# A change to a kernel

A Trainium2 kernel in raw Bass. Each change is traced through the code before it is run; then its result is given, and at the end why.

## The inputs

The reference program's inputs, by name, type and shape:

~~~text
x: float32 [10000, 768]
src: int32 [2500]
dst: int32 [2500]
L0_gnn_W1: float32 [768, 768]
L0_gnn_att_src1: float32 [768]
L0_gnn_att_dst1: float32 [768]
L0_gnn_b1: float32 [768]
L0_gnn_W2: float32 [768, 768]
L0_gnn_att_src2: float32 [768]
L0_gnn_att_dst2: float32 [768]
L0_gnn_b2: float32 [768]
L1_gnn_W1: float32 [768, 768]
L1_gnn_b1: float32 [768]
L1_gnn_W2: float32 [768, 768]
L1_gnn_b2: float32 [768]
~~~

## The kernel

This version passes the check below. Parts that the changes do not touch are left out, as marked.

~~~python
from contextlib import ExitStack
import concourse.bass as bass
from concourse import mybir
P = 128
F32 = mybir.dt.float32
F16 = mybir.dt.float16
I32 = mybir.dt.int32
ALU = mybir.AluOpType
ACT = mybir.ActivationFunctionType
AX_X = mybir.AxisListType.X
RMAX = bass.bass_isa.ReduceOp.max
NEG_SLOPE = 0.2
EPS = 1e-5
TINY = 1e-30
FAR = 1e30
EXPONENT = 0x7F800000
UP = 2.0 ** 12
UP_LN = 2.0 ** 10
class Tile:
    def __init__(self, g, layer, pos, mixed=False, chain=False):
# ... lines 21 to 32 stand in the diff
        seq.append(Tile(len(seq), *what, **more))
        return seq[-1]
    def part(name, layer, first, pairs, sources):
        begin[name] = len(seq)
        open_, a, b = [], 0, 0
        while a < pairs or b < len(sources) or open_:
            if open_ and len(seq) - open_[0].g >= APART:
                one = open_.pop(0)
                one.then = put(4, one.pos, chain=True)
                one.then.of = one
            elif a < pairs and b >= min(4, len(sources)) and (b == len(sources) or a * (len(sources) - 8) <= (b - 4) * pairs):
# ... lines 44 to 48 left out
    begin["1"] = 0
    for pos in range(NT):
        put(1, pos)
    begin["2"] = len(seq)
    for pos in range(FREE):
        put(2, pos)
    begin["2m"] = len(seq)
    for pos in range(FREE, NT):
        put(2, pos, mixed=True)
    part("3", 3, 0, chains[0], range(PURE, FREE))
    begin["3m"] = len(seq)
    for pos in range(FREE, NT):
        put(3, pos, mixed=True)
    part("4", 4, chains[0], chains[1], range(PURE, FREE))
    begin["4m"] = len(seq)
    for pos in range(FREE, NT):
        put(4, pos, mixed=True)
    part("5", 4, chains[0] + chains[1], PURE - chains[0] - chains[1], ())
    begin["end"] = len(seq)
    return seq, begin
def number_tiles(seq):
    n = dict.fromkeys(("ln", "top", "k", "li", "x", "c", "r"), 0)
# ... lines 71 to 74 left out
    for t in seq:
        if t.layer in (1, 3):
            t.ln = n["ln"]
            n["ln"] += 1
        else:
            t.top = n["top"]
            n["top"] += 1
# ... lines 82 to 84 left out
        if t.crossed:
            t.xn = next_of("crossed") - 1
# ... lines 87 to 90 left out
        elif t.loaded:
# ... lines 92 to 120 left out
def wait(e, sem, value):
    if value > 0:
        e.wait_ge(sem, value)
def build(nc, x, src, dst, weight, att_src, att_dst, bias, out):
    N, D = x.shape
    E = src.shape[0]
    KC = D // P
    HALF = D // 2
    NT = -(-N // P)
# ... lines 130 to 133 left out
    assert ER * EC == E and EC * P == -(-E // P) * P
    EP = EC * P
    SLOTS = P - 1
    ET = EC
    assert ET * SLOTS >= E and (ET - 1) * SLOTS < E
    PAD = NP - 1
    assert PAD >= N
    FREE = (NP - E - 1) // P
    PURE = (NP - 2 * E - 1) // P
# ... lines 143 to 145 left out
    assert NP * EP <= 2 ** 25
    rank_at = {2 + (5 * c) // 3: c for c in range(EC)}
    RANKED = max(rank_at) + 2
    COUNTED = RANKED + 1
    TURNED = COUNTED + 4
    ORDER = TURNED + 4
    EACH = 4
# ... lines 153 to 158 stand in the diff
    GATS = (1, 2)
    T, begin = order_of_tiles(NT, PURE, FREE, CHAINS)
    totals = number_tiles(T)
    G = len(T)
    def tile(w, k):
        return T[w + k] if 0 <= w + k < G else None
    rows_at = {(t.layer, t.pos): t for t in T}
    EDGES = {1: begin["2"] + 2, 2: begin["3"] + 2}
# ... lines 167 to 173 stand in the diff
                j, r = divmod(w - b, 2)
                return layer, (j if j < ET else None), (j - 1 if r == 0 and j > 0 else None), r == 0
        return None
    def rows_of(layer):
        return [max([t.row_count for t in T if t.layer == layer and t.stored and t.slot == s] + [0]) * 16 for s in range(2)]
    FROM = {1: 0, 2: PURE, 3: PURE, 4: PURE}
    table = {n: nc.dram_tensor(f"rows_{n}", [ROWS - FROM[n] * P, D], F32).ap() for n in (1, 2, 3, 4)}
    pure_rows = nc.dram_tensor("pure_rows", [PURE * P, D], F32).ap()
# ... lines 182 to 187 left out
    with ctx:
        def sb(name, shape, dt=F32):
            return ctx.enter_context(nc.sbuf_tensor(name, shape, dt))
        def sem(name):
            return ctx.enter_context(nc.semaphore(name))
        w_hi = [sb(f"w_hi{s}", [P, KC, D], F16) for s in range(2)]
        w_lo = [sb(f"w_lo{s}", [P, KC, D], F16) for s in range(2)]
        w_raw = sb("w_raw", [P, KC * D])
        w_of = {1: 0, 2: 1, 3: 0, 4: 1}
        w_scale = sb("w_scale", [P, 4, 4])
        w_top = sb("w_top", [P, 4, KC])
# ... lines 199 to 202 left out
        z_hi = [sb(f"z_hi{s}", [P, KC, P], F16) for s in range(2)]
        z_lo = [sb(f"z_lo{s}", [P, KC, P], F16) for s in range(2)]
        row_out = [sb(f"row_out{s}", [P, D]) for s in range(2)]
        x1_keep = [sb(f"x1_keep{s}", [P, D]) for s in range(KEEP)]
        z_cross = [b[:, :].bitcast(F16).rearrange("p (c q) -> p c q", q=P) for b in x1_keep]
        res = [sb(f"res{s}", [P, D + 1]) for s in range(3)]
        z_half = [b[:, 0:D].bitcast(F16) for b in res]
        x_rows_in = row_in + row_x
        bn = [sb(f"bn{s}", [P, 12]) for s in range(2)]
        mv = [sb(f"mv{s}", [P, 2]) for s in range(4)]
        veps = [sb(f"veps{s}", [P, 1]) for s in range(4)]
        rstd = [sb(f"rstd{s}", [P, 1]) for s in range(4)]
        nmr = [sb(f"nmr{s}", [P, 1]) for s in range(4)]
        top = [sb(f"top{s}", [P, 1]) for s in range(4)]
        topc = [sb(f"topc{s}", [P, 1]) for s in range(4)]
        shrink = [sb(f"shrink{s}", [P, 1]) for s in range(4)]
        grow = [sb(f"grow{s}", [P, 1]) for s in range(4)]
        bias_bc = {n: sb(f"bias_bc{n}", [P, D]) for n in (1, 2, 3, 4)}
        atts_bc = sb("atts_bc", [P, D])
        attd_bc = sb("attd_bc", [P, D])
        ident = sb("ident", [P, P])
        ones = sb("ones", [P, P])
        upper = sb("upper", [P, P])
        half_neg = sb("half_neg", [P, 1])
# ... lines 227 to 238 left out
        e_f = sb("e_f", [P, 7, EC])
        e_rank = sb("e_rank", [P, 4, EC])
        edge_mem = sb("edge_mem", [P, 6 * D + 2])
        onehot = edge_mem[:, 0:5 * P].bitcast(F16).rearrange("p (k c) -> p k c", k=2)
# ... lines 243 to 249 stand in the diff
        dst_both = sb("dst_both", [P, 2, ET])
        dst_in, dst_of = dst_both[:, 0, :], dst_both[:, 1, :]
        flag_cnt = sb("flag_cnt", [P, 3, NT])
        scan = [sb(f"scan{s}", [P, 3, NT]) for s in range(3)]
# ... lines 254 to 263 left out
        dinv_grow = sb("dinv_grow", [P, 2, NT])
        eg = [edge_mem[:, s * (D + 1):(s + 1) * (D + 1)] for s in range(2)]
        eh = [edge_mem[:, 2 + (2 + s) * D:2 + (3 + s) * D] for s in range(2)]
        pos_src = sb("pos_src", [P, ET], I32)
        pos_dst = sb("pos_dst", [P, ET], I32)
        pos_base = sb("pos_base", [P, ET], I32)
        e_tmp = edge_mem[:, 2 + 4 * D:2 + 5 * D]
# ... lines 271 to 276 stand in the diff
        dots = sb("dots", [P, 3])
        score = sb("score", [P, 2])
        lrelu = sb("lrelu", [P, 2])
        e_max = [sb(f"e_max{s}", [P, 1]) for s in range(2)]
# ... lines 281 to 292 left out
        e_small = ps_e[:, 1, HALF:HALF + P]
        sort_ps = ps_e[:, 0, 0:4 * ET]
        count_ps = ps_e[:, 1, 0:NT]
        begins_ps = ps_e[:, 1, NT:2 * NT]
# ... lines 297 to 303 stand in the diff
        setup_step = sem("setup_step")
        w_loaded = [sem(f"w_loaded{c}") for c in range(KC)]
        w_max = sem("w_max")
        w_max_all = sem("w_max_all")
# ... lines 308 to 314 left out
        half_ready = sem("half_ready")
        rest_ready = sem("rest_ready")
        half_crossed = [sem(f"half_crossed{s}") for s in range(KEEP)]
        rest_crossed = [sem(f"rest_crossed{s}") for s in range(KEEP)]
# ... lines 319 to 324 left out
        mean_var = sem("mean_var")
# ... lines 326 to 331 left out
        grow_ready = sem("grow_ready")
        z_ready = sem("z_ready")
# ... lines 334 to 336 left out
        h_ready = sem("h_ready")
        row_ready = sem("row_ready")
# ... lines 339 to 379 left out
        e_stored = sem("e_stored")
# ... lines 381 to 393 left out
        def input_of(t):
            if t.layer == 1:
                return x_rows_in[t.in_slot]
            if t.layer == 3 and t.chain:
                return x1_keep[t.c % KEEP]
            return pre[t.slot]
        def table_tile(layer, pos):
            rows, at = (table[layer], pos - FROM[layer]) if pos >= FROM[layer] else (pure_rows, pos)
            return rows[at * P:(at + 1) * P, :]
        def rows_free(e, t):
            ago = next((p for p in reversed(T[:t.g]) if p.loaded and p.in_slot == t.in_slot), None)
            if ago is not None:
                if ago.layer == 1:
                    x_read(e, ago)
                else:
                    e.wait_ge(in_used, ago.k + 1)
        def x_read(e, t):
            if t.crossed:
                e.wait_ge(half_ready, t.xn + 1)
            else:
                e.wait_ge(z_ready, t.g + 1)
        def z_free(e, t):
            if t.g >= 2:
                ago = T[t.g - 2]
                if ago.crossed:
                    e.wait_ge(rest_ready, ago.xn + 1)
                else:
                    e.wait_ge(z_turned, ago.tn + 1)
        @block.sync
        def _(sp):
            def load_w(layer, c):
                if layer > 1 and c == 0:
                    sp.wait_ge(w_ready, (layer - 1) * KC)
                sp.dma_start(w_part(c), weight[layer][c * P:(c + 1) * P, :]).then_inc(w_loaded[c], 16)
            def row_of(v):
                return bass.AP(v.tensor, v.offset, [[0, P], [1, v.shape[0]]])
            def load_x(t):
                rows = LAST if t.pos == NT - 1 else P
                rows_free(sp, t)
                sp.dma_start(x_rows_in[t.in_slot][0:rows, :], x[t.pos * P:t.pos * P + rows, :]).then_inc(x_loaded[t.in_slot], 16)
            def cross_half(t):
                s = t.xn % KEEP
                sp.wait_ge(half_ready, t.xn + 1)
                if t.xn >= KEEP:
                    sp.wait_ge(h_ready, t.g - KEEP + 1)
                sp.dma_start_transpose(z_cross[s][:, 0:KC, :], z_half[t.xn % 3][:, 0:D]).then_inc(half_crossed[s], 16)
            def cross_rest(t):
                s = t.xn % KEEP
                sp.wait_ge(rest_ready, t.xn + 1)
                sp.dma_start_transpose(z_cross[s][:, KC:2 * KC, :], z_half[t.xn % 3][:, D:2 * D]).then_inc(rest_crossed[s], 16)
            def load(t):
                rows_free(sp, t)
                of = rows_at[(t.layer - 1, t.pos)]
                sp.wait_ge(row_stored[of.slot], of.row_count * 16)
                sp.dma_start(row_in[t.in_slot][:, :], table_tile(t.layer - 1, t.pos)).then_inc(sp_loaded[t.in_slot], 16)
            def store(t):
                sp.wait_ge(row_ready, t.g + 1)
                sp.dma_start(table_tile(t.layer, t.pos), row_out[t.slot][:, :]).then_inc(row_stored[t.slot], 16)
            def load_x1(t):
                of = rows_at[(3, t.pos)]
                sp.wait_ge(x1_stored[of.slot], of.x1_count * 16)
                wait(sp, res_stored[t.res_slot], t.res_before * 16)
                wait(sp, base_stored[t.res_slot], t.base_before * 16)
                sp.dma_start(res[t.res_slot][:, 0:D], x1_rows[t.pos * P:(t.pos + 1) * P, :]).then_inc(x1_loaded[t.res_slot], 16)
            def store_x1(t):
                sp.wait_ge(x1_ready, t.x + 1)
                sp.dma_start(x1_rows[t.pos * P:(t.pos + 1) * P, :], pre[t.slot][:, :]).then_inc(x1_stored[t.slot], 16)
            def edge_store(layer, h, j):
# ... lines 462 to 464 left out
                    sp.wait_ge(edge_done, h + 3)
                sp.dma_start(table_tile(layer, NT + j), e_out[:, :]).then_inc(e_stored, 16)
            def window(w):
                t = tile(w, 4)
# ... lines 469 to 475 stand in the diff
                    store(t)
                t = tile(w, 2)
                if t and t.crossed:
                    cross_rest(t)
                t = tile(w, 3)
                if t and t.crossed:
# ... lines 482 to 489 left out
                if t and t.layer == 4 and t.mixed:
                    sp.wait_ge(res_ready, t.r + 1)
                    sp.dma_start(base_rows[(t.pos - FREE) * P:(t.pos - FREE + 1) * P, :], res[t.res_slot][:, :]).then_inc(base_stored[t.res_slot], 16)
# ... lines 493 to 497 left out
                    j = plain_at[w - 1]
                    edge_store(3, j + 2 * ET, j)
            def load_graph():
                sp.wait_ge(graph_padded, 1)
# ... lines 502 to 510 stand in the diff
                sp.dma_start(atts_bc[:, :], row_of(att_src[layer])).then_inc(atts_loaded, 16)
                sp.dma_start(attd_bc[:, :], row_of(att_dst[layer])).then_inc(atts_loaded, 16)
            def store_positions():
                sp.wait_ge(pos_ready, 1)
# ... lines 515 to 528 left out
            sp.sem_inc(e_stored, 16)
            for w in range(-4, G + 1):
                if w == -2:
                    for c in range(KC):
                        load_w(1, c)
                    load_graph()
                if w >= 9 and w % 2 == 1 and w < 9 + 2 * KC:
                    load_w(2, (w - 9) // 2)
                if w == COUNTED + 1:
                    store_dst()
                if COUNTED + 3 <= w < COUNTED + 7:
                    load_masks(w - COUNTED - 3)
                if w == TURNED + 2:
# ... lines 542 to 552 stand in the diff
                    for c in range(KC):
                        load_w(4, c)
                window(w)
            for s in range(3):
                sp.wait_ge(res_stored[s], totals[("res", s)] * 16)
# ... lines 558 to 560 left out
        def _(pool):
            def gather(to, idx, rows, done):
                pool.indirect_dma_start(out=to, out_offset=None, in_=rows,
                                        in_offset=bass.IndirectOffsetOnAxis(ap=idx, axis=0)).then_inc(done, 16)
            def scatter(rows, idx, frm, done, limit=None):
                more = {} if limit is None else dict(bounds_check=limit, oob_is_err=False)
                pool.indirect_dma_start(out=rows, out_offset=bass.IndirectOffsetOnAxis(ap=idx, axis=0),
                                        in_=frm, in_offset=None, **more).then_inc(done, 16)
            def norm_factors(t):
                s, k = t.slot4, t.ln
                pool.wait_ge(mean_var, k + 1)
                nc.gpsimd.tensor_scalar(veps[s][:, :], mv[s][:, 1:2], EPS, UP_LN ** -2, ALU.add, ALU.mult).then_inc(var_eps, 1)
                pool.wait_ge(var_eps, k + 1)
                nc.gpsimd.tensor_tensor(rstd[s][:, :], veps[s][:, :], half_neg[:, :], ALU.pow).then_inc(rstd_done, 1)
                pool.wait_ge(rstd_done, k + 1)
                nc.gpsimd.tensor_scalar(nmr[s][:, :], mv[s][:, 0:1], rstd[s][:, 0:1], -1.0, ALU.mult, ALU.mult).then_inc(norm_ready, 1)
            def load(t):
                if t.by_pool:
                    if t.mixed and t.pos == FREE:
                        pool.wait_ge(e_stored, 16 * ((t.layer - 1) * ET + 1))
                    rows_free(pool, t)
                    rows = ROWS if t.mixed else NP
                    if t.layer == 2 and t.pos < 6:
                        ahead = t.pos + 2 + -(-2 * E // P)
                        rows = ahead * P
                        for s in range(2):
                            pool.wait_ge(row_stored[s], (ahead + 1 - s) // 2 * 16)
                    elif t.layer == 2 and t.pos == 6:
                        rows_complete(1)
                    idx = perm if not t.mixed else perm_agg if t.layer == 2 else pos_agg
                    gather(row_in[t.in_slot][:, :], idx[:, t.pos:t.pos + 1], table[t.layer - 1][0:rows - FROM[t.layer - 1] * P, :], pool_loaded[t.in_slot])
                if t.layer == 3:
                    ago = next((p for p in reversed(T[:t.g]) if p.layer == 3 and (t.x - p.x) == 2), None)
                    if ago is not None:
                        pool.wait_ge(in_used, ago.k + 1)
                    gather(row_x[t.x % 2][:, :], perm_x[:, t.pos:t.pos + 1], x, x_ready[t.x % 2])
# ... lines 597 to 599 left out
            def store_result(t):
                pool.wait_ge(res_ready, t.r + 1)
                scatter(out, perm_out[:, t.pos:t.pos + 1], res[t.res_slot][:, 0:D], res_stored[t.res_slot], N - 1)
# ... lines 603 to 620 left out
            def plain_rows_free():
                rows_complete(3)
                pool.wait_ge(edge_done, 2 * ET + 2)
                pool.wait_ge(w_ready, 4 * KC)
# ... lines 625 to 629 left out
                pool.wait_ge(edge_done, 3 * ET + 2)
            def last_store(j):
                s = j % 2
                pool.wait_ge(edge_done, j + (3 * ET + 3))
                wait(pool, f_stored[1 - s], (j + 1) // 2 * 16)
# ... lines 635 to 641 stand in the diff
                    store_result(t)
                if gat := gat_of(w):
                    layer, j, _, first = gat
                    if first and j is not None and j + 1 < ET:
                        edge_rows(layer, j + 1)
                for layer, at in ((3, plain_at), (4, last_at)):
                    if w in at and 4 <= at[w] + 3 < ET:
                        sum_rows(layer, at[w] + 3)
                    for k in range(2):
                        if w == min(at) - 2 + k:
                            if k == 0:
                                (plain_rows_free if layer == 3 else last_rows_free)()
                            sum_rows(layer, 2 * k)
                            sum_rows(layer, 2 * k + 1)
                t = tile(w, 3)
# ... lines 657 to 663 stand in the diff
            def sqrt_degree():
                pool.wait_ge(sqrt_in, 1)
                nc.gpsimd.tensor_tensor(dinv[:, :], perm_f[:, 2, :], work[:, 2, :], ALU.pow).then_inc(sqrt_done, 1)
            nc.gpsimd.iota(iota_c[:, :], [[1, P]], base=0, channel_multiplier=0, allow_small_or_imprecise_dtypes=True)
            nc.gpsimd.iota(iota_m1[:, :], [[1, P]], base=-1, channel_multiplier=0, allow_small_or_imprecise_dtypes=True)
# ... lines 669 to 679 left out
            for w in range(-4, G + 1):
                if w == ORDER:
                    pool.wait_ge(places_ready, 1)
                if w == ORDERED + 1:
                    pool.wait_ge(perm_ready, 1)
                if w == begin["2"] + 2:
                    sqrt_degree()
                if w == begin["2m"]:
                    pool.wait_ge(pos_stored, 16)
                for layer, name in ((1, "2"), (2, "3")):
                    if w == begin[name] + 1:
# ... lines 691 to 695 left out
                if ORDER <= w < SCATTERED:
                    for c in range((w - ORDER) * EACH, min(NT, (w - ORDER + 1) * EACH)):
                        scatter(meta_rows, place_i[:, c:c + 1], meta[:, c, :], meta_stored)
                if begin["2m"] <= w < begin["2m"] + ET:
                    find_positions(w - begin["2m"])
        @block.scalar
        def _(act):
            def split_w(layer, c):
                act.wait_ge(w_scaled, layer)
                act.wait_ge(w_loaded[c], 16 * layer)
                if layer > 2:
                    act.wait_ge(h_ready, begin["2"] if layer == 3 else begin["3"])
                nc.scalar.activation(w_hi[w_of[layer]][:, c, :], w_part(c), ACT.Copy,
                                     scale=w_scale[:, layer - 1, 3:4]).then_inc(w_hi_ready, 1)
            def evict(t):
                act.wait_ge(h_ready, t.g + 1)
                if t.g >= 2:
                    ago = T[t.g - 2]
                    if ago.stored:
                        act.wait_ge(row_stored[ago.slot], ago.row_count * 16)
                    if ago.layer == 4:
                        act.wait_ge(x1_used, ago.r + 1)
                    if ago.layer == 3 and ago.chain:
                        act.wait_ge(in_used, ago.then.k + 1)
                if t.layer == 1:
                    scale = w_scale[:, 0, 0:1]
                else:
                    act.wait_ge(grow_ready, t.k + 1)
                    scale = grow[t.slot4][:, 0:1]
                nc.scalar.activation(pair(row_out[t.slot]), psum_pair(ps_h[t.slot]), ACT.Copy, scale=scale).then_inc(row_ready, 1)
            def upper_parts(t):
                act.wait_ge(z_turned, t.tn + 1)
                wait(act, h_ready, t.g - 1)
                nc.scalar.activation(pair3(z_hi[t.slot]), psum_pair(ps_z), ACT.Copy).then_inc(z_hi_ready, 1)
            def make_z(t):
                z_free(act, t)
                if t.layer in (1, 3):
                    act.wait_ge(norm_ready, t.ln + 1)
                    if t.layer == 1:
                        act.wait_ge(x_loaded[t.in_slot], t.in_count * 16)
                    nc.scalar.activation(z[t.slot][:, :], input_of(t)[:, :], ACT.Relu, bias=nmr[t.slot4][:, 0:1],
                                         scale=rstd[t.slot4][:, 0:1]).then_inc(z_ready, 1)
                else:
                    act.wait_ge(shrink_ready, t.top + 1)
                    nc.scalar.activation(z[t.slot][:, :], input_of(t)[:, :], ACT.Relu,
                                         scale=shrink[t.slot4][:, 0:1]).then_inc(z_ready, 1)
            def make_half(t):
# ... lines 743 to 750 stand in the diff
                    layer, now, before, first = gat
                    h0 = (layer - 1) * ET
                if gat and before is not None:
                    weights_turn(before + h0)
# ... lines 755 to 757 left out
                if t and not t.crossed:
                    upper_parts(t)
                t = tile(w, 2)
                if t and not t.crossed:
                    make_z(t)
                t = tile(w, 3)
                if t and t.crossed:
# ... lines 765 to 783 left out
            def weights(h):
                act.wait_ge(negmax_ready, h + 1)
                nc.scalar.activation(e_wt[:, :], e_arg[:, :], ACT.Exp, bias=e_negmax[:, 0:1])
                nc.scalar.activation(e_self[:, :], lrelu[:, 1:2], ACT.Exp, bias=e_negmax[:, 0:1]).then_inc(weights_done, 1)
# ... lines 788 to 790 left out
            def divide(h):
                act.wait_ge(den_inv, h + 1)
                act.wait_ge(e_stored, (h + 1) * 16)
                nc.scalar.activation(e_out[:, :], e_tmp[:, :], ACT.Copy, scale=e_den[:, 1:2]).then_inc(e_out_ready, 1)
# ... lines 795 to 803 left out
            for w in range(-4, G + 1):
                if w == 0:
                    for c in range(KC):
                        split_w(1, c)
                for layer, first in ((2, TURNED + 6), (3, begin["2"] + 43), (4, begin["3"] + 1)):
                    if first <= w < first + KC:
# ... lines 810 to 812 left out
        def _(pe):
            def turn(t):
                pe.wait_ge(z_ready, t.g + 1)
                wait(pe, z_lo_ready, t.tn)
                for c in range(KC):
# ... lines 818 to 820 left out
            first_use = {layer: min(t.g for t in T if t.layer == layer) for layer in (1, 2, 3, 4)}
            def products(t, side_step):
                s = t.slot
                if t.crossed:
                    k = t.xn % KEEP
                    pe.wait_ge(half_crossed[k], (t.xn // KEEP + 1) * 16)
                    pe.wait_ge(rest_crossed[k], (t.xn // KEEP + 1) * 16)
                    zh, zl = z_cross[k][:, 0:KC, :], z_cross[k][:, KC:2 * KC, :]
# ... lines 829 to 831 left out
                wait(pe, row_ready, t.g - 1)
                hi, lo = w_hi[w_of[t.layer]], w_lo[w_of[t.layer]]
                for c in range(KC):
                    if t.g == first_use[t.layer]:
                        pe.wait_ge(w_ready, (t.layer - 1) * KC + c + 1)
                    for zp, wp in ((zh, hi), (zh, lo), (zl, hi)):
                        for a in range(2):
                            last = nc.tensor.matmul(ps_h[s][:, a, 0:HALF], zp[:, c, :], wp[:, c, a * HALF:(a + 1) * HALF],
                                                    start=(c == 0 and zp is zh and wp is hi),
                                                    stop=(c == KC - 1 and zp is zl))
                    if c == KC - 1:
                        last.then_inc(h_ready, 1)
                    elif c % 2 == 1:
# ... lines 845 to 860 left out
            def window(w):
                t = tile(w, 1)
                if t and not t.crossed:
                    turn(t)
                gat = gat_of(w)
                def side_step(k):
                    if k == 0:
                        if w == COUNTED:
                            prefixes()
                        if w == TURNED:
                            turn_positions()
                        if w == ORDERED - 1:
                            turn_meta()
                        for layer, at in max_at.items():
                            if w == at:
                                all_max(layer)
                    if gat and k == 0:
# ... lines 878 to 880 left out
                        elif not first and now is not None:
# ... lines 882 to 910 left out
            def all_max(layer):
# ... lines 912 to 914 left out
                nc.tensor.matmul(w_max_ps, ones[:, :], w_diag, start=True, stop=True, skip_group_check=True).then_inc(w_max_all, 1)
            def clear():
                for a in range(2):
                    last = nc.tensor.matmul(ps_e[:, a, :], e_out[:, 0:P], zeros, start=True, stop=True, skip_group_check=True)
# ... lines 919 to 942 left out
        def _(dve):
# ... lines 944 to 948 left out
            V = nc.vector
            def max_w(layer, c):
                dve.wait_ge(w_loaded[c], 16 * layer)
                part = V.tensor_reduce(w_top[:, layer - 1, c:c + 1], w_part(c), AX_X, ALU.max, apply_absolute_value=True)
# ... lines 953 to 958 stand in the diff
                dve.wait_ge(w_max_all, layer)
                step(V.tensor_reduce(sc[:, 1:2], w_max_ps, AX_X, ALU.max))
                step(V.tensor_scalar(sc[:, 1:2], sc[:, 1:2], TINY, None, ALU.max))
                step(V.tensor_scalar(sc[:, 2:3].bitcast(I32), sc[:, 1:2].bitcast(I32), EXPONENT, None, ALU.bitwise_and))
# ... lines 963 to 966 left out
            def low_w(layer, c):
                dve.wait_ge(w_hi_ready, (layer - 1) * KC + c + 1)
# ... lines 969 to 972 left out
            def statistics(t, rows):
                s = t.slot
                wait(dve, mean_var, t.ln - 1)
                for a in range(2):
                    last = V.bn_stats(bn[s][:, 6 * a:6 * a + 6], rows[:, a * HALF:(a + 1) * HALF])
                last.then_inc(stats_done, 1)
                dve.wait_ge(stats_done, t.ln + 1)
                V.bn_aggr(mv[t.slot4][:, :], bn[s][:, :]).then_inc(mean_var, 1)
# ... lines 981 to 999 stand in the diff
                    loaded(t)
                    rows = row_in[t.in_slot]
# ... lines 1002 to 1010 stand in the diff
                    dve.wait_ge(in_used, t.k + 1)
                    V.tensor_reduce(top[s4][:, :], pre[s][:, :], AX_X, ALU.max).then_inc(top_found, 1)
                    dve.wait_ge(top_found, t.pos - FREE + 1)
                else:
                    V.tensor_tensor_reduce(pre[s][:, :], rows[:, :], b[:, :], 1.0, -FAR, ALU.add, ALU.max,
                                           top[s4][:, :]).then_inc(in_used, 1)
                    dve.wait_ge(in_used, t.k + 1)
                V.tensor_scalar(topc[s4][:, :], top[s4][:, :], TINY, 1.0 / UP, ALU.max, ALU.mult).then_inc(top_kept, 1)
                dve.wait_ge(top_kept, t.top + 1)
                V.reciprocal(shrink[s4][:, :], topc[s4][:, :]).then_inc(shrink_ready, 1)
                by = w_scale[:, 1, 2:3] if t.layer == 2 else dinv_grow[:, 1, t.pos:t.pos + 1]
                V.tensor_scalar(grow[s4][:, :], topc[s4][:, :], by, None, ALU.mult).then_inc(grow_ready, 1)
# ... lines 1023 to 1025 left out
            def low_rows(t):
                half = z_half[t.xn % 3]
                dve.wait_ge(half_ready, t.xn + 1)
                if t.xn >= 3:
                    ago = t.xn - 3
                    dve.wait_ge(rest_crossed[ago % KEEP], (ago // KEEP + 1) * 16)
                V.tensor_tensor(half[:, D:2 * D], z[t.slot][:, :], half[:, 0:D], ALU.subtract).then_inc(rest_ready, 1)
            def result(t):
                to = res[t.res_slot]
                dve.wait_ge(row_ready, t.g + 1)
                if t.chain:
                    wait(dve, res_stored[t.res_slot], t.res_before * 16)
                    wait(dve, base_stored[t.res_slot], t.base_before * 16)
                    V.tensor_tensor(to[:, 0:D], row_out[t.slot][:, :], x1_keep[t.of.c % KEEP][:, :], ALU.add).then_inc(x1_used, 1)
                else:
                    dve.wait_ge(x1_loaded[t.res_slot], t.x1_loads * 16)
                    if t.mixed:
                        V.tensor_scalar(to[:, D:D + 1], dinv[:, t.pos:t.pos + 1], 1.0, None, ALU.mult)
                        V.scalar_tensor_tensor(to[:, 0:D], row_out[t.slot][:, :], dinv[:, t.pos:t.pos + 1], to[:, 0:D],
# ... lines 1045 to 1050 stand in the diff
                h, slot = j + (layer - 1) * ET, j % 2
                if 0 in which:
                    dve.wait_ge(e_rows[slot], ((layer - 1) * (ET // 2) + j // 2 + 1) * 32)
                    if j == 0:
                        dve.wait_ge(atts_loaded, layer * 32)
# ... lines 1056 to 1060 left out
            def edge_scores(layer, j):
                h, slot = j + (layer - 1) * ET, j % 2
                wait(dve, weights_done, h)
# ... lines 1064 to 1080 left out
            def edge_sums(layer, j):
# ... lines 1082 to 1090 left out
                else:
                    dve.wait_ge(e_stored, (h + 1) * 16)
                    base = last_base[j % 4]
                    V.tensor_tensor(e_out[:, 0:SPLIT], base[:, 0:SPLIT], e_lo, ALU.add)
                    V.tensor_tensor(e_out[:, SPLIT:D], base[:, SPLIT:D], ps_e[:, 1, 0:D - SPLIT], ALU.add).then_inc(edge_done, 1)
# ... lines 1096 to 1138 left out
            def add_reach(k):
                at, d = k % 2, reaches[k]
                V.tensor_copy(scan[1 - at][:, :, 0:d], scan[at][:, :, 0:d])
                step(V.tensor_tensor(scan[1 - at][:, :, d:NT], scan[at][:, :, d:NT], scan[at][:, :, 0:NT - d], ALU.add))
# ... lines 1143 to 1152 left out
            def node_positions():
                at = len(reaches) % 2
                incl, before = scan[at], scan[1 - at]
# ... lines 1156 to 1196 left out
            def order_complete():
# ... lines 1198 to 1203 left out
                step(V.tensor_scalar(work[:, 0, :], perm_f[:, 2, :], 0.0, None, ALU.is_gt))
                step(V.tensor_tensor(work[:, 1, :], perm_f[:, 1, :], node_id[:, :], ALU.subtract))
                step(V.tensor_tensor(work[:, 1, :], work[:, 1, :], work[:, 0, :], ALU.mult))
                step(V.scalar_tensor_tensor(pos_agg[:, :], work[:, 1, :], -float(PURE * P), node_id[:, :], ALU.add, ALU.add))
                for s in range(2):
# ... lines 1209 to 1215 stand in the diff
            def dinv_exact():
                dve.wait_ge(sqrt_done, 1)
                step(V.tensor_tensor(work[:, 0, :], dinv[:, :], dinv[:, :], ALU.mult))
                step(V.tensor_tensor(work[:, 0, :], work[:, 0, :], perm_f[:, 2, :], ALU.mult))
                step(V.tensor_scalar(work[:, 0, :], work[:, 0, :], -0.5, 1.5, ALU.mult, ALU.add))
                step(V.tensor_tensor(dinv[:, :], dinv[:, :], work[:, 0, :], ALU.mult))
            def grow3():
                step(V.tensor_scalar(dinv_grow[:, 0, :], dinv[:, :], w_scale[:, 2, 2:3], 1.0 / UP_LN, ALU.mult, ALU.mult))
            def grow4():
                step(V.tensor_scalar(dinv_grow[:, 1, :], dinv[:, :], w_scale[:, 3, 2:3], None, ALU.mult))
# ... lines 1226 to 1242 left out
            def last_result(j):
                s, base = j % 2, last_base[j % 4]
                dve.wait_ge(e_summed, j + (3 * ET + 1))
                wait(dve, f_stored[s], (j // 2) * 16)
# ... lines 1247 to 1251 left out
            def window(w):
# ... lines 1253 to 1257 left out
                if t and not t.crossed:
                    low_parts(t)
                t = tile(w, 2)
                if t and t.crossed:
                    low_rows(t)
                if w == -1:
                    scale_w(1)
                    for c in range(KC):
# ... lines 1266 to 1275 left out
                    if not first and now is not None:
                        edge_max(layer, now)
                t = tile(w, 3)
                if t and not t.crossed:
# ... lines 1280 to 1286 stand in the diff
                    mask_make(w - MASKS)
                if w in plain_at:
                    edge_sums(3, plain_at[w])
                if w in last_at:
# ... lines 1291 to 1298 left out
            dve.wait_ge(consts_ready, 2)
            for w in range(-4, G + 1):
                if w == -1:
                    for c in range(KC):
# ... lines 1303 to 1311 stand in the diff
                            grow4()
                    if low_from <= w < low_from + KC:
                        low_w(layer, w - low_from)
                if w == RANKED:
# ... lines 1316 to 1322 left out
                if w == TURNED + 1:
                    keep_positions()
                    last_edges(0, ET // 2)
                if w == TURNED + 2:
                    last_edges(ET // 2, ET)
                if w == TURNED + 3:
                    node_places()
                if w == ORDERED:
                    order_complete()
                if w == ORDERED + 2:
                    degrees()
                if w == begin["2"] + 4:
                    dinv_exact()
                    grow3()
                if w == begin["4"]:
# ... lines 1338 to 1359 left out
~~~

## The check

Each version is built for the chip and then run in the instruction-level simulator with its race detector on. The run must end, and the outputs must be finite and agree with the reference within bounds. A version can fail by a data race, a semaphore race, a deadlock, NaN or inf, wrong values, a read of memory that it has not written, or a refusal by the build. The simulator fills memory that was never written with NaN and refuses most reads of bytes that still belong to an earlier tile.

## Change 1, to the kernel above

~~~diff
--- before.py
+++ after.py
@@ -21,12 +21,13 @@
         self.g, self.layer, self.pos, self.mixed, self.chain = g, layer, pos, mixed, chain
         self.slot, self.slot4 = g % 2, g % 4
         self.of = self.then = None
-        self.crossed = layer == 1 and g >= FIRST_CROSSED
+        self.crossed = layer == 1 and g >= FIRST_CROSSED or layer == 2 and g >= SECOND_CROSSED
         self.loaded = not (chain and layer == 4)
         self.stored = not (chain and layer >= 3)
         self.by_pool = layer == 2 or (mixed and layer > 2)
 APART = 5
 FIRST_CROSSED = 6
+SECOND_CROSSED = 124
 def order_of_tiles(NT, PURE, FREE, chains):
     seq, begin = [], {}
     def put(*what, **more):
@@ -153,6 +154,7 @@
     SCATTERED = ORDER + -(-NT // EACH)
     ORDERED = SCATTERED + 5
     MASKS = ORDER + 3
+    W3_AT = SCATTERED + 1
     assert ORDERED + 8 < NT
     CHAINS = (14, 10)
     KEEP = 6
@@ -167,7 +169,8 @@
     plain_at = {begin["4"] + 4 + (3 * j) // 2: j for j in range(ET)}
     last_at = {begin["5"] + 4 + (27 * j) // 20: j for j in range(ET)}
     assert len(plain_at) == len(last_at) == ET
-    max_at = {2: TURNED + 4, 3: ORDERED + 1, 4: begin["2m"] + 14}
+    max_at = {2: TURNED + 4, 3: W3_AT + 2 + 2 * KC, 4: begin["2m"] + 14}
+    assert max_at[3] + 1 < EDGES[1]
     def gat_of(w):
         for layer, b in EDGES.items():
             if b <= w <= b + 2 * ET:
@@ -243,7 +246,6 @@
         meta_t = edge_mem[:, 10 * P:13 * P]
         rows_t = edge_mem[:, 13 * P:14 * P]
         ranks4 = edge_mem[:, 14 * P:14 * P + 4 * ET]
-        w_diag = edge_mem[:, 15 * P:16 * P]
         sorts = sb("sorts", [P, 2, 4 * ET], F16)
         sorted_src = sb("sorted_src", [P, ET], I32)
         sorted_dst_i = sb("sorted_dst_i", [P, ET], I32)
@@ -271,6 +273,7 @@
         e_prod = edge_mem[:, 2 + 5 * D:2 + 6 * D]
         e_out = sb("e_out", [P, D])
         zeros = e_out[:, 0:512]
+        w_diag = e_out[:, 512:512 + P]
         last_src = [b[:, 0:D] for b in (eg[0], eg[1], eh[0], eh[1])]
         last_base = [w_raw[:, s * (D + 1):(s + 1) * (D + 1)] for s in range(4)]
         last_out = [e_tmp, e_out[:, :]]
@@ -297,7 +300,7 @@
         perm_ps = ps_e[:, 0, 0:3 * NT]
         w_max_ps = ps_e[:, 0, 384:384 + P]
         consts_ready = sem("consts_ready")
-        params_loaded = sem("params_loaded")
+        bias_loaded = {n: sem(f"bias_loaded{n}") for n in (1, 2, 3, 4)}
         atts_loaded = sem("atts_loaded")
         graph_loaded = sem("graph_loaded")
         graph_padded = sem("graph_padded")
@@ -469,7 +472,7 @@
                 if t and t.loaded and not t.by_pool and not t.crossed:
                     (load_x if t.layer == 1 else load)(t)
                 t = tile(w, 6)
-                if t and t.crossed:
+                if t and t.crossed and t.layer == 1:
                     load_x(t)
                 t = tile(w, -1)
                 if t and t.stored:
@@ -502,9 +505,8 @@
                 sp.dma_start(e_src[0:ER, :], src.rearrange("(p c) -> p c", c=EC)).then_inc(graph_loaded, 16)
                 sp.dma_start(e_dst[0:ER, :], dst.rearrange("(p c) -> p c", c=EC)).then_inc(graph_loaded, 16)
                 sp.dma_start(row_cmp[:, 0:E].bitcast(I32), row_of(dst)).then_inc(graph_loaded, 16)
-            def load_params():
-                for n in (1, 2, 3, 4):
-                    sp.dma_start(bias_bc[n][:, :], row_of(bias[n])).then_inc(params_loaded, 16)
+            def load_bias(n):
+                sp.dma_start(bias_bc[n][:, :], row_of(bias[n])).then_inc(bias_loaded[n], 16)
             def load_atts(layer):
                 if layer > 1:
                     sp.wait_ge(dots_done, 3 * ET)
@@ -542,11 +544,13 @@
                     store_positions()
                 if w == SCATTERED + 1:
                     load_meta()
-                if w == ORDERED:
-                    load_params()
+                for n, at in ((1, ORDERED - 3), (2, ORDERED + 20), (3, ORDERED + 22), (4, ORDERED + 24)):
+                    if w == at:
+                        load_bias(n)
+                if w == ORDERED + 5:
                     load_atts(1)
-                if MASKS + 6 <= w < MASKS + 6 + KC:
-                    load_w(3, w - MASKS - 6)
+                if W3_AT <= w < W3_AT + 2 * KC and (w - W3_AT) % 2 == 0:
+                    load_w(3, (w - W3_AT) // 2)
                 if w == EDGES[1] + 2 * ET + 3:
                     load_atts(2)
                 if w == begin["2"] + 56:
@@ -635,7 +639,10 @@
                 scatter(out, sorted_dst_i[:, j:j + 1], last_out[s], f_stored[s], N - 1)
             def window(w):
                 t = tile(w, 4)
-                if t:
+                if t and not t.crossed:
+                    load(t)
+                t = tile(w, 5)
+                if t and t.crossed:
                     load(t)
                 t = tile(w, -1)
                 if t and t.layer == 4:
@@ -657,7 +664,7 @@
                 if t and t.layer in (1, 3) and not t.crossed:
                     norm_factors(t)
                 t = tile(w, 4)
-                if t and t.crossed:
+                if t and t.crossed and t.layer == 1:
                     norm_factors(t)
                 if w - 1 in last_at:
                     last_store(last_at[w - 1])
@@ -743,8 +750,12 @@
                 if t.xn >= 3:
                     ago = t.xn - 3
                     act.wait_ge(half_crossed[ago % KEEP], (ago // KEEP + 1) * 16)
-                nc.scalar.activation(z_half[t.xn % 3][:, 0:D], input_of(t)[:, :], ACT.Relu, bias=nmr[t.slot4][:, 0:1],
-                                     scale=rstd[t.slot4][:, 0:1]).then_inc(half_ready, 1)
+                if t.layer == 1:
+                    nc.scalar.activation(z_half[t.xn % 3][:, 0:D], input_of(t)[:, :], ACT.Relu, bias=nmr[t.slot4][:, 0:1],
+                                         scale=rstd[t.slot4][:, 0:1]).then_inc(half_ready, 1)
+                else:
+                    nc.scalar.activation(z_half[t.xn % 3][:, 0:D], input_of(t)[:, :], ACT.Relu,
+                                         scale=shrink[t.slot4][:, 0:1]).then_inc(half_ready, 1)
             def window(w):
                 gat = gat_of(w)
                 if gat:
@@ -953,6 +964,8 @@
                 if c == KC - 1:
                     step(part)
                     step(V.tensor_reduce(w_scale[:, layer - 1, 0:1], w_top[:, layer - 1, :], AX_X, ALU.max))
+                    if layer == 4:
+                        dve.wait_ge(e_stored, (ET + 1) * 16)
                     V.tensor_scalar(w_diag, ident[:, :], w_scale[:, layer - 1, 0:1], None, ALU.mult).then_inc(w_max, 1)
             def scale_w(layer):
                 sc = w_scale[:, layer - 1, :]
@@ -981,19 +994,27 @@
             def prepare_first(t):
                 loaded(t)
                 statistics(t, x_rows_in[t.in_slot])
+            def pre_free(t):
+                ago = T[t.g - 2]
+                x_read(dve, ago)
             def prepare_third(t):
                 to = input_of(t)
                 loaded(t)
                 dve.wait_ge(x_ready[t.x % 2], (t.x // 2 + 1) * 16)
-                wait(dve, z_ready, t.g - 1)
+                pre_free(t)
                 if not t.chain:
                     wait(dve, x1_stored[t.slot], t.x1_before * 16)
+                elif t.c < KEEP:
+                    dve.wait_ge(h_ready, begin["3"])
                 V.tensor_tensor(to[:, :], row_in[t.in_slot][:, :], row_x[t.x % 2][:, :], ALU.add).then_inc(in_used, 1)
                 dve.wait_ge(in_used, t.k + 1)
+                if t.x == 0:
+                    dve.wait_ge(bias_loaded[2], 16)
                 V.tensor_tensor(to[:, :], to[:, :], bias_bc[2][:, :], ALU.add).then_inc(x1_ready, 1)
                 dve.wait_ge(x1_ready, t.x + 1)
                 statistics(t, to)
                 V.tensor_scalar(grow[t.slot4][:, :], dinv_grow[:, 0, t.pos:t.pos + 1], 1.0, None, ALU.mult).then_inc(grow_ready, 1)
+            first_of = {layer: min(t.g for t in T if t.layer == layer) for layer in (2, 4)}
             def prepare_even(t):
                 s, s4 = t.slot, t.slot4
                 if t.loaded:
@@ -1002,9 +1023,11 @@
                 else:
                     dve.wait_ge(row_ready, t.of.g + 1)
                     rows = row_out[t.of.slot]
-                wait(dve, z_ready, t.g - 1)
+                pre_free(t)
                 wait(dve, x1_stored[s], t.x1_before * 16)
                 b = bias_bc[t.layer - 1]
+                if t.g in first_of.values():
+                    dve.wait_ge(bias_loaded[t.layer - 1], 16)
                 if t.layer == 4 and t.mixed:
                     V.scalar_tensor_tensor(pre[s][:, :], rows[:, :], dinv[:, t.pos:t.pos + 1], b[:, :],
                                            ALU.mult, ALU.add).then_inc(in_used, 1)
@@ -1045,6 +1068,8 @@
                                                ALU.mult, ALU.add).then_inc(x1_used, 1)
                     else:
                         V.tensor_tensor(to[:, 0:D], row_out[t.slot][:, :], to[:, 0:D], ALU.add).then_inc(x1_used, 1)
+                if t.r == 0:
+                    dve.wait_ge(bias_loaded[4], 16)
                 dve.wait_ge(x1_used, t.r + 1)
                 V.tensor_tensor(to[:, 0:D], to[:, 0:D], bias_bc[4][:, :], ALU.add).then_inc(res_ready, 1)
             def edge_dots(layer, j, which):
@@ -1209,7 +1234,6 @@
                     step(V.memset(eg[s][:, D:D + 1], 1.0))
                 dve.sem_inc(perm_ready, 1)
             def degrees():
-                dve.wait_ge(params_loaded, 16 * 4)
                 step(V.tensor_scalar(perm_f[:, 2, :], perm_f[:, 2, :], 1.0, None, ALU.add))
                 step(V.memset(work[:, 2, :], -0.5))
                 dve.sem_inc(sqrt_in, 1)
@@ -1280,7 +1304,7 @@
                     (prepare_first if t.layer == 1 else prepare_third if t.layer == 3 else prepare_even)(t)
                 t = tile(w, 4)
                 if t and t.crossed:
-                    prepare_first(t)
+                    (prepare_first if t.layer == 1 else prepare_even)(t)
                 if w in rank_at:
                     rank_column(rank_at[w])
                 if MASKS <= w < MASKS + ET:
@@ -1303,9 +1327,10 @@
                         max_w(1, c)
                 if w == 1:
                     graph_columns()
-                for layer, top_from, low_from in ((2, 19, TURNED + 6), (3, MASKS + 12, begin["2"] + 43), (4, begin["2m"] + 4, begin["3"] + 1)):
-                    if top_from <= w < top_from + KC:
-                        max_w(layer, w - top_from)
+                for layer, top_from, each, low_from in ((2, 22, 1, TURNED + 6), (3, W3_AT + 3, 2, begin["2"] + 43),
+                                                        (4, begin["2m"] + 4, 1, begin["3"] + 1)):
+                    if top_from <= w < top_from + each * KC and (w - top_from) % each == 0:
+                        max_w(layer, (w - top_from) // each)
                     if w == max_at[layer] + 1:
                         scale_w(layer)
                         if layer == 4:
~~~

### Trace

1. Hunks in order.
- `crossed` now also covers layer 2 with g >= 124.
- `W3_AT` is added. `max_at[3]` moves.
- `w_diag` moves from `edge_mem` to `e_out[:, 512:640]`.
- `params_loaded` becomes `bias_loaded[n]`.
- SP: `load_x` at offset 6 is for layer 1 only. The bias, attention and W3 loads are spread out.
- Pool: crossed gathers move to offset 5. `norm_factors` at offset 4 is for layer 1 only.
- ACT: `make_half` gains a `shrink` form.
- DVE: a wait before the layer 4 `w_diag`, `pre_free`, an `x1_keep` wait, bias waits, `prepare_even` at offset 4 for crossed tiles, and new `max_w` times.

2. `w_diag` in `e_out`. `zeros` ends at column 512, so columns 512:640 are disjoint from it, and the slice fits if D >= 640. Does the layer 3 write meet edge output? The assert puts `scale_w(3)` at `max_at[3] + 1 < EDGES[1]`. `scale_w` waits `w_max_all`, so PE has read the diagonal before DVE starts the edge work that leads to `den_inv` and ACT's `divide`. For layer 4, `e_stored` starts at 16 through `sp.sem_inc`, and ET stores bring it to (ET + 1) * 16. That is exactly the new wait, so all layer 1 edge stores have read `e_out`.

3. Biases. Bias 1 is waited at the first layer 2 tile and bias 3 at the first layer 4 tile (`first_of`). Bias 2 is waited at `t.x == 0`, and bias 4 in `result` at `t.r == 0` before the add. The printed readers are all on DVE, and each wait stands in front of its first read. Each semaphore takes one increment of 16. Any other use of `params_loaded` would be in lines left out.

4. W3. Loads are issued at W3_AT, +2, ..., and `max_w(3, c)` runs at W3_AT + 3 + 2c. The last is at W3_AT + 1 + 2*KC, one window before `max_at[3]`. Each waits `w_loaded[c]` >= 48. Layer 2 maxima at 22 onwards follow loads at 9, 11, ... and still wait 32. These close.

5. Crossed buffers. `z_cross` is `x1_keep`, and `z_half` is `res`. Can a layer 3 chain row overwrite `x1_keep` while PE still reads it? `elif t.c < KEEP: dve.wait_ge(h_ready, begin["3"])` waits for every layer 2 product. In part "3" four sources come first, so the first chain tile is g = begin["3"] + 4, prepared at w = begin["3"] + 1, after PE's window for the last layer 2 tile. No cycle shows. For `res`, a chain `result` waits `row_ready`, hence `h_ready`, hence PE's `rest_crossed` waits for all earlier tiles.

6. Transpose slots. `cross_half` waits `h_ready, t.g - KEEP + 1`. For g = 124 that is 119, while the slot's previous user was a layer 1 tile, so the wait is more than enough. SP reaches it at w = 121 and PE makes product 118 at w = 118. All transposes come from SP, one stream.

7. `pre`. Tile 124 is prepared at w = 120 and waits `z_ready` >= 123 (z of 122, ACT w = 120). Tile 126 at w = 122 waits `half_ready` of 124, whose `make_half` sits at ACT's `tile(w, 3)`, w = 121. The body under that `if` is left out, but SP's `cross_half` at offset 3 and DVE's `low_rows` at offset 2 fit it. `pre` is covered.

8. Four-slot scalars. Who reads `grow[s4]`? `evict` does: `act.wait_ge(grow_ready, t.k + 1)`, then `scale = grow[t.slot4][:, 0:1]`. Layer 1 uses `w_scale[:, 0, 0:1]` instead, so crossed tiles never used `grow` before. Now a crossed layer 2 tile t writes `grow[t % 4]` in DVE window t - 4, and the earlier holder is t - 4, whose product PE makes in window t - 4.

9. What orders that write after `evict(t - 4)` for an uncrossed tile? `prepare_even(t)` ran at w = t - 3, after `low_parts(t - 2)` in the same window. That belongs with ACT's `upper_parts(t - 2)` of window t - 3, past ACT's window t - 4. The body of `low_parts` is left out, but the distance was one window larger.

10. Take t = 130, crossed, w = 126, slot 2. DVE's waits up to the write:
- `low_rows(128)`: `half_ready` of 128, ACT window 125, and `rest_crossed` of tile 125, SP window 123.
- `x1_stored`: no layer 3 tile has stored yet.

None reaches ACT's `evict(126)`, which needs `h_ready` >= 127, that is PE's product of 126 in window 126. ACT's `make_half(128)` in window 125 comes before it in ACT's queue.

11. Could another path supply it? The SP cross waits reach only `h_ready` of tiles six further back, and SP's store in window 123 reaches `row_ready` of 122. `low_w(3, c)` waits `w_hi_ready`, issued before ACT's window of the same w, so `evict(w)` is not included. `result` waits `row_ready` but serves layer 4 only. The edge phase begins at begin["2"] + 2, and nothing printed in it waits on a tile's `row_ready`. The exact place of `evict` in ACT's window is left out, but it cannot complete before the product of its own tile.

12. So `V.tensor_scalar(grow[s4]...)` for tile t and ACT's read of the same [P, 1] slot by `evict(t - 4)` are unordered. If DVE runs ahead, tile t - 4 is scaled by another tile's factor. `shrink` escapes: its reader is ACT's z and half step of t - 4, which precedes that of t - 2, which `pre_free` covers. `topc` and `top` stay on DVE.

13. Weighing. The `w_diag` move, the biases, W3 and the aliased buffers close on printed lines. The four-deep `grow` ring is one slot short for layer 2 tiles prepared four windows ahead, and the race detector needs only the missing order, not a bad schedule. No deadlock shows earlier. What remains open is a wait hidden in `loaded` or another omitted line. The forecast is a data race on `grow` between DVE and ACT, in the first crossed layer 2 tiles.

Verdict before the run: it fails with a data race (chance of passing: 22 in 100).

### Result

The version failed with a data race.

~~~text
RaceCondition: Single-core race (core 0)
READ(grow0) without proper synchronization with prior op WRITE(grow0) which is DVE instruction #1405, but this READ is only synchronized with DVE instructions through #1395.
Prior Instruction I-25788 : DVE TensorScalarPtr out=[dt.float32@grow0_set:[[1, 128], [1, 1]]] in=[dt.float32@topc0_set:[[1, 128], [1, 1]], dt.float32@w_scale_set+6:[[16, 128], [1, 1]]] op0=AluOpType.mult reverse0=False op1=AluOpType.bypass reverse1=False apply_transpose=False is_tensor_scalar_addr=False is_scalar_tensor_tensor=False is_tensor_tensor_scan=False negate_second_output=False  update:S[grow_ready]++1
Current Instruction I-6430 : ACT Activation wait:S[grow_ready]>=42 out=[dt.float32@row_out0_set:[[768, 128], [1, 768]]] in=[dt.float32@ps_h0_set:[[1024, 128], [512, 2], [1, 384]], 0, dt.float32@grow0_set:[[1, 128], [1, 1]], 0] func=ActivationFunctionType.Copy  update:S[row_ready]++1
~~~

## Trying a fix

Step 12 found this: I-25788 is the `grow_ready` write in `prepare_even`, and I-6430 the scaling read in `evict`, which is synchronized with DVE only through #1395, not #1405. Slot `grow0` is rewritten four tiles later. Eight slots cure it without making DVE wait for its own window's product.

~~~diff
--- before.py
+++ after.py
@@ -220,5 +220,5 @@
         topc = [sb(f"topc{s}", [P, 1]) for s in range(4)]
         shrink = [sb(f"shrink{s}", [P, 1]) for s in range(4)]
-        grow = [sb(f"grow{s}", [P, 1]) for s in range(4)]
+        grow = [sb(f"grow{s}", [P, 1]) for s in range(8)]
         bias_bc = {n: sb(f"bias_bc{n}", [P, D]) for n in (1, 2, 3, 4)}
         atts_bc = sb("atts_bc", [P, D])
@@ -729,5 +729,5 @@
                 else:
                     act.wait_ge(grow_ready, t.k + 1)
-                    scale = grow[t.slot4][:, 0:1]
+                    scale = grow[t.g % 8][:, 0:1]
                 nc.scalar.activation(pair(row_out[t.slot]), psum_pair(ps_h[t.slot]), ACT.Copy, scale=scale).then_inc(row_ready, 1)
             def upper_parts(t):
@@ -1014,5 +1014,5 @@
                 dve.wait_ge(x1_ready, t.x + 1)
                 statistics(t, to)
-                V.tensor_scalar(grow[t.slot4][:, :], dinv_grow[:, 0, t.pos:t.pos + 1], 1.0, None, ALU.mult).then_inc(grow_ready, 1)
+                V.tensor_scalar(grow[t.g % 8][:, :], dinv_grow[:, 0, t.pos:t.pos + 1], 1.0, None, ALU.mult).then_inc(grow_ready, 1)
             first_of = {layer: min(t.g for t in T if t.layer == layer) for layer in (2, 4)}
             def prepare_even(t):
@@ -1043,5 +1043,5 @@
                 V.reciprocal(shrink[s4][:, :], topc[s4][:, :]).then_inc(shrink_ready, 1)
                 by = w_scale[:, 1, 2:3] if t.layer == 2 else dinv_grow[:, 1, t.pos:t.pos + 1]
-                V.tensor_scalar(grow[s4][:, :], topc[s4][:, :], by, None, ALU.mult).then_inc(grow_ready, 1)
+                V.tensor_scalar(grow[t.g % 8][:, :], topc[s4][:, :], by, None, ALU.mult).then_inc(grow_ready, 1)
             def low_parts(t):
                 dve.wait_ge(z_hi_ready, t.tn + 1)
~~~

The write for tile t now meets the read for t - 8. `pre_free` waits for the half step of t - 2, which ACT issues in window t - 5, very likely after `evict(t - 8)`. Uncrossed tiles wait for a still later z step. No wait is added, so no new cycle arises. Four [P, 1] tensors cost little SBUF, though its total is not printed. A left-out reader of `grow` or a second hidden race is the main risk. Chance of passing: 77 in 100.

The patched version passed the check.

The run confirms the cause: with eight `grow` slots and no new wait, the race is gone. It cures the fault and gives up only four small buffers; the patched version was not run on a chip. The forecast's "Uncrossed tiles wait for a still later z step" is not general: `pre_free` goes by T[t.g - 2], so the first two tiles after each run of crossed tiles wait for `half_ready`. That `evict(t - 8)` comes first was a guess at left-out lines.

## Why change 1 failed

A rotating slot may be rewritten only after its last reader on another engine, and only semaphores give that order, by the Trainium skill's architecture page. Before the change `prepare_even` wrote one window later, likely behind `low_parts(t - 2)`; layer 1 crossed tiles used `w_scale` and had no `grow`. On a chip a row tile could be scaled by another tile's factor (not run).

The trace in hindsight. Steps 8 to 12 decided it: the four-slot `grow` ring, ACT's read in `evict`, and waits that never reach `evict(t - 4)`. The message confirms the buffer, both engines and the direction, a later write ahead of the read.

Recounted: 124 - 6 + 1 = 119; `z_ready` >= 123 for tile 124; 130 % 4 = 2; `evict(126)` needs `h_ready` >= 127; the last `max_w(3, c)` at W3_AT + 1 + 2*KC.

Step 9 rested on the left-out body of `low_parts`, step 11 in part on the unprinted place of `evict`. The result settles the doubt of step 13: no omitted wait ordered the pair. That the ring is "one slot short" does not hold for a crossed tile t where t - 2 and t - 3 are crossed too: with five slots the write would meet `evict(t - 5)`, which ACT issues one window after the half step of t - 2. The patched version's pass agrees with steps 2 to 7, which found no other fault.

To carry over. When a producer is moved earlier, recount every rotating buffer it writes against its last reader on any other engine. A buffer that the earlier users of that path never read, as `grow` was for layer 1 crossed tiles, needs its own check.
